# A change to a kernel

A Trainium2 kernel in raw Bass. Each change is traced through the code before it is run; then its result is given, and at the end why.

## The inputs

From the reference program:

~~~python
kernel_name = 'mk_adaln_d1_jaxref_r8_c98aa2'
~~~

The reference program's inputs, by name, type and shape:

~~~text
L0_attn_x: float32 [2, 2048, 128]
L0_attn_a_param: float32 [128]
L0_attn_w_in: float32 [8, 16, 16]
L0_attn_w_a: float32 [8, 16, 16]
L0_ffn_rw1: float32 [128, 512]
L0_ffn_rb1: float32 [512]
L0_ffn_rw2: float32 [512, 8]
L0_ffn_rb2: float32 [8]
L0_ffn_w1: float32 [8, 128, 512]
L0_ffn_b1: float32 [8, 512]
L0_ffn_w2: float32 [8, 512, 128]
L0_ffn_b2: float32 [8, 128]
L0_c: float32 [2, 128]
L0_wmod: float32 [128, 768]
~~~

## The kernel

This version passes the check below. Parts that the changes do not touch are left out, as marked.

~~~python
from contextlib import ExitStack
import concourse.bass as bass
from concourse import mybir
ALU = mybir.AluOpType
ACT = mybir.ActivationFunctionType
AX = mybir.AxisListType
F32 = mybir.dt.float32
BF16 = mybir.dt.bfloat16
F16 = mybir.dt.float16
I32 = mybir.dt.int32
U32 = mybir.dt.uint32
P = 128
EPS = 1e-5
GATE_FLOOR = 0.25
def adaln_block(nc, x, a_param, w_in, w_a, rw1, rb1, rw2, rb2, w1, b1, w2, b2, c, wmod, out):
    B, T, D = x.shape
    NH, HB, _ = w_in.shape
    HID = rw1.shape[1]
    NE = rw2.shape[1]
    TOK = B * T
    NT = TOK // P
    GT = 4
    G = GT * P
    NG = TOK // G
    GPB = NG // B
    HC = HID // P
    TOPK = 2
    HALVES = 2
    SL = HALVES * P
    REG = TOK + SL
    ROW = D + 2
    WE = HID + HC
    W2E = HC * D + 1
    U = 12
    EARLY = (GPB * G * TOPK - NE * (SL - 1)) // SL + 1
    MID = EARLY + (GPB * G * TOPK + NE * (SL - 1)) // SL - EARLY
    TILES = (TOPK * TOK + NE * (SL - 1)) // SL
    KT = TOK // SL
    LATE = TILES - EARLY
    NENT = 2 * NE
    assert D == P and HC == GT and B == 2 and NG == 8 and TILES >= 3 * U and EARLY == 9 and MID == 23
    x_t = x.rearrange("b (n p) d -> p (b n) d", p=P)
    out_t = out.rearrange("b (n p) d -> p (b n) d", p=P)
    with ExitStack() as ctx:
        def sb(name, shape, dt=F32):
            return ctx.enter_context(nc.sbuf_tensor(name, shape, dt))
# ... lines 47 to 49 left out
            return ctx.enter_context(nc.semaphore(name))
        sorted_rows = nc.dram_tensor("sorted_rows", [NE * REG + SL, ROW], F32)
        expert_out = nc.dram_tensor("expert_out", [TOPK * TOK, D], F32)
        xs = sb("xs", [P, NT, D])
        wx_bd = sb("wx_bd", [P, P])
# ... lines 55 to 60 stand in the diff
        NSB = HC + NE * HC + NE
        small = sb("small", [NSA, P])
        smallb = sb("smallb", [NSB, P])
        smallT = sb("smallT", [P, NSA])
        smallbT = sb("smallbT", [P, NSB])
        cT = smallT[:, 0:B]
        apar = smallT[:, B:B + 1]
        rb1_s = smallbT[:, 0:HC]
        b1_c = smallbT[:, HC:NSB - NE].rearrange("p (e h) -> p e h", h=HC)
        b2_c = smallbT[:, NSB - NE:NSB].unsqueeze(2)
# ... lines 71 to 75 left out
        gac = sb("gac", [P, 3, B])
        sbB = sb("sbB", [P, B, D])
        cbB = sb("cbB", [P, B, D])
        gbB = sb("gbB", [P, B, D])
        gbS = sb("gbS", [P, B, D])
# ... lines 81 to 87 stand in the diff
        ve1 = sb("ve1", [P, NT])
        rs1 = sb("rs1", [P, NT])
        st2 = sb("st2", [P, NT, 6])
        mv2 = sb("mv2", [P, NT, 2])
        ve2 = sb("ve2", [P, NT])
        rs2 = sb("rs2", [P, NT])
        shared = sb("shared", [P, U * SL])
        xn = shared[:, 0:2 * GT * D].rearrange("p (r j d) -> p r j d", r=2, d=D)
        ta = shared[:, 2 * G:4 * G].rearrange("p (r t) -> p r t", r=2)
        wmod_s = shared[:, 4 * G:4 * G + 6 * D]
        csil_b = shared[:, 4 * G + 6 * D:4 * G + 6 * D + B * P].rearrange("p (b t) -> p b t", b=B)
        yo = shared[:, :].rearrange("p (u n d) -> p u n d", u=U, d=D)
        hT = sb("hT", [P, TOK])
        tx = sb("tx", [P, TOK])
        av = sb("av", [P, TOK])
        qv = sb("qv", [P, TOK])
        yv = hT
        rows = sb("rows", [P, NT, TOPK, ROW])
        h2T = sb("h2T", [P, 2, G])
        hr = [z[:, 0:HC * G].rearrange("p (h t) -> p h t", h=HC) for z in (av, qv)]
# ... lines 108 to 114 stand in the diff
        mk = sb("mk", [P, 2, TOPK, GT, NE])
# ... lines 116 to 123 stand in the diff
        padr = sb("padr", [P, HALVES, ROW])
        kthr = sb("kthr", [1, NE, 2, KT])
        tauf = sb("tauf", [1, LATE])
        taus = sb("taus", [1, 2, LATE])
        taus2 = sb("taus2", [1, 2, LATE])
        one = sb("one", [1, NENT])
        cmpk = sb("cmpk", [1, NE, 2, KT])
# ... lines 131 to 142 left out
        pad_i = sb("pad_i", [1, NE], I32)
        xr = tx[:, 0:U * HALVES * ROW].rearrange("p (u n r) -> p u n r", u=U, n=HALVES)
        hsT = hT[:, 0:2 * HC * SL].rearrange("p (r h t) -> p r h t", r=2, h=HC)
# ... lines 146 to 149 left out
        y01 = [z[:, h * GPB * G + i * TOPK * G:h * GPB * G + (i + 1) * TOPK * G]
               .rearrange("p (k n d) -> p k n d", k=TOPK, d=D)
               for h in range(B) for z in (av, qv) for i in range(GPB // TOPK)]
        bank = [ps(f"bank{i}", [P, 512]) for i in range(8)]
        def sems(*names):
            return [sem(n) for n in names]
        s_x = sems(*(f"s_x{g}" for g in range(NG)))
        s_small, s_smallb, s_turnb, s_colsb, s_csb = sems("s_small", "s_smallb", "s_turnb", "s_colsb", "s_csb")
        s_wmod, s_wc, s_rw, s_w1, s_w2 = sems("s_wmod", "s_wc", "s_rw", "s_w1", "s_w2")
        s_zero, s_ident, s_const, s_wsel, s_wbd, s_turned, s_cols, s_absa, s_ecs, s_esp, s_cs = sems(
            "s_zero", "s_ident", "s_const", "s_wsel", "s_wbd", "s_turned", "s_cols", "s_absa", "s_ecs",
            "s_esp", "s_cs")
        s_modc, s_modb, s_modok, s_softp, s_modrow, s_dve = sems(
            "s_modc", "s_modb", "s_modok", "s_softp", "s_modrow", "s_dve")
# ... lines 164 to 172 stand in the diff
        s_xr = sems(*(f"s_xr{i}" for i in range(U)))
        s_txp, s_xT, s_w1t, s_w2t, s_l1, s_hs, s_l2, s_yT_e, s_yturn, s_yo, s_fin = sems(
            "s_txp", "s_xT", "s_w1t", "s_w2t", "s_l1", "s_hs", "s_l2", "s_yT_e", "s_yturn", "s_yo", "s_fin")
        s_out = sem("s_out")
        s_sc = sems(*(f"s_sc{i}" for i in range(U)))
        s_y01 = sems(*(f"s_y01_{g}" for g in range(NG)))
        rows_i = rows[:, :, :, :].bitcast(I32)
# ... lines 180 to 189 stand in the diff
            return slice(g * G, (g + 1) * G)
        def tiles(g):
            return slice(g * GT, (g + 1) * GT)
        PLAN = {
# ... lines 194 to 206 stand in the diff
                stats1:0 setup:0 norm1:0 setup2:0 soft:0 colsb:0 mods:0 stats1:1 csilb:0 stats1:2 norm1:1 stats1:3
                norm1:2 input:0 norm1:3 stats1:4 scan:0 norm1:4 stats1:5 input:1 resid:0 rowsA:0 input:2 norm1:5
                norm2:0 scan:1 input:3 scan:2 resid:1 scan:3 norm2:1 resid:2 consts:0 stats1:6 resid:3 norm2:2 top2:0
                norm1:6 place:0 input:4 input:5 scan:4 norm2:3 top2:1 stats1:7 place:1 resid:4 scan:5 norm1:7 top2:2
                norm2:4 resid:5 place:2 input:6 norm2:5 scan:6 top2:3 resid:6 place:3 input:7 table1:0 norm2:6 scan:7
                top2:4 resid:7 place:4 w1:0 norm2:7 w2:0 w1:1 xT:0 xT:1 top2:5 w1:2 place:5 table1b:0 rowsB:0 xT:2
                w2:1 w1:3 top2:6 xT:3 sc:0 place:6 w1:4 w2:2 xT:4 top2:7 w2:3 sc:1 place:7 xT:5 w1:5 sc:2 w2:4 w2:5
                xT:6 w1:6 sc:3 table2:0 xT:7 w1:7 w1:8 sc:4 w2:6 xT:8 sc:5 w2:7 w2:8 sc:6 w1:9 xT:9 xT:10 sc:7 w1:10
                xT:11 w1:11 w2:9 sc:8 w1:12 w2:10 w2:11 xT:12 sc:9""",
# ... lines 216 to 227 stand in the diff
                rstd2:3 send:0 send:1 rstd1:7 send:2 rstd2:4 send:3 rstd2:5 send:4 send:5 rstd2:6 send:6 send:7
                rstd2:7 send:8 send:9 send:10 send:11 send:12 send:13 send:14 send:15 scat:0 scat:1 scat:2 scat:3
                scat:4 scat:5 scat:6 scat:7 scat:8 scat:9 scat:10 scat:11 scat:12""",
        }
        PLAN = {engine: [(part.split(":")[0], int(part.split(":")[1])) for part in parts.split()]
# ... lines 233 to 236 left out
        READ = {"turn_x": s_hT, "turn_y": s_res, "turn_h": s_h2T}
        TURNS = [part for part in PLAN["tensor"] if part[0] in READ]
        DUAL = len([part for part in PLAN["tensor"][:PLAN["tensor"].index(("tx", 0))] if part[0] in READ])
# ... lines 240 to 242 left out
        def turn_bank(name, g):
            return bank[turn_slot(name, g)]
# ... lines 245 to 250 left out
        TILE_READ = {"tx": s_xT, "ty": s_yo}
        TILE_TURNS = [part for part in PLAN["tensor"] if part[0] in TILE_READ]
        def wait_tile_bank(pe, name, s):
            if not static(s) or (name, s) not in TILE_TURNS:
                if name == "tx":
# ... lines 256 to 287 left out
        def _(sp):
            sp.dma_start(xs[:, tiles(0), :], x_t[:, tiles(0), :]).then_inc(s_x[0], 16)
            sp.dma_start(wmod_s, wmod).then_inc(s_wmod, 16)
            for g in range(1, GPB):
# ... lines 292 to 298 stand in the diff
                sp.dma_start(w1_s[:, e * WE:e * WE + HID], w1[e]).then_inc(s_w1, 16)
                sp.dma_start(w2_s[:, e * W2E:e * W2E + HC * D].rearrange("p (c d) -> p c d", c=HC),
                             w2[e].rearrange("(c p) d -> p c d", p=P)).then_inc(s_w2, 16)
            def padding(row):
                sp.dma_start(sorted_rows[row, :].rearrange("(n p) r -> p n r", p=P),
                             padr[:, :, :]).then_inc(s_pad, 16)
            sp.wait_ge(s_const, 7)
            padding(slice(NE * REG, NE * REG + SL))
            def load(s, u):
                r = sp.value_load(tab[0:1, 0, bass.ds(s, 1)], min_val=0, max_val=NE * REG)
                if not (static(s) and s < U):
                    sp.wait_ge(s_sc[u], 16 * HALVES * (rounds(s, u) - 1))
                sp.dma_start(xr[:, u, :, :], sorted_rows[bass.ds(r, SL), :]
                             .rearrange("(n p) r -> p n r", p=P)).then_inc(s_xr[u], 16)
            def load_y(g):
                for k in range(TOPK):
                    sp.dma_start(y01[g][:, k, :, :],
                                 expert_out[k * TOK + g * G:k * TOK + (g + 1) * G, :]
                                 .rearrange("(n p) d -> p n d", p=P)).then_inc(s_y01[g], 16)
            sp.wait_ge(s_tab, 1)
            sp.wait_ge(s_disp[0], 16 * TOPK * GPB * GT)
            for s in range(EARLY):
                if s * HALVES * ROW + HALVES * ROW > GPB * G and s * HALVES * ROW <= GPB * G:
                    sp.wait_ge(s_y, NG)
                load(s, s % U)
            sp.wait_ge(s_pads, 1)
            for e in range(NE):
                padding(bass.ds(sp.value_load(pad_i[0:1, e:e + 1], min_val=e * REG, max_val=e * REG + TOK), SL))
            sp.wait_ge(s_tab, 2)
            sp.wait_ge(s_pad, 16 * (NE + 1))
            sp.wait_ge(s_disp[1], 16 * TOPK * GPB * GT)
            for s in range(EARLY, UNROLLED * U):
                load(s, s % U)
            def first_batch():
                landed(sp, MID - 1)
# ... lines 334 to 338 left out
            expert_steps(sp, load_and_y, TILES, first_batch)
            for g in range(TILES - LOOPS * U + 1, GPB):
                load_y(g)
            for g in range(GPB):
                sp.wait_ge(s_fin, g + 1)
                sp.dma_start(out_t[:, tiles(g), :], y01[g][:, 0, :, :]).then_inc(s_out, 16)
            landed(sp, TILES - 1)
            for g in range(GPB, NG):
                load_y(g)
        @block.gpsimd
        def _(pool):
# ... lines 350 to 355 stand in the diff
                p.affine_select(out=ident[:, :], in_=ident[:, :], compare_op=ALU.not_equal, fill=1.0,
                                base=0, pattern=[[-1, P]], channel_multiplier=1).then_inc(s_ident, 1)
            def blocks(_):
                pool.wait_ge(s_wc, 32)
                for w_c, w_bd in ((wx_c, wx_bd), (wa_c, wa_bd)):
                    blocks = w_bd[:, :].rearrange("p (h e) -> p h e", h=NH)
                    ins = p.affine_select(out=blocks, in_=w_c[:, :].unsqueeze(1).to_broadcast([P, NH, HB]),
# ... lines 363 to 369 left out
                                          pattern=[[HB, NH], [0, HB]], channel_multiplier=-1)
                ins.then_inc(s_wbd, 1)
            def rstd1(g):
                pool.wait_ge(s_var1, g + 1)
# ... lines 374 to 384 stand in the diff
                p.iota(iota_i[0:1, 256:256 + NE * 2 * KT], pattern=[[REG, NE], [SL - 1, 2], [SL, KT]], base=0,
                       channel_multiplier=0).then_inc(s_const, 1)
                for k in range(TOPK):
# ... lines 388 to 394 stand in the diff
                pool.wait_ge(s_var2, g + 1)
                p.tensor_tensor(rs2[:, tiles(g)], ve2[:, tiles(g)], half_neg[:, :], ALU.pow).then_inc(s_rstd2, 1)
            def dispatch(n):
                pool.wait_ge(s_slot, 2 * n // GT + 1)
                pool.wait_ge(s_dup, 2 * n // GT + 1)
                for t in (2 * n, 2 * n + 1):
                    for k in range(TOPK):
                        p.indirect_dma_start(
                            sorted_rows[:, :], bass.IndirectOffsetOnAxis(ap=sloti[:, k, t:t + 1], axis=0),
                            rows[:, t, k, :], None).then_inc(s_disp[t // (GPB * GT)], 16)
            last_row = pool.to_reg(TOPK * TOK - 1)
            def scatter(s):
                pool.wait_ge(s_yo, s + 1)
                for n in range(HALVES):
                    p.indirect_dma_start(
                        expert_out[:, :], bass.IndirectOffsetOnAxis(ap=xr_i[:, s % U, n, D + 1:D + 2], axis=0),
                        yo[:, s % U, n, :], None, bounds_check=last_row, oob_is_err=False).then_inc(s_sc[s % U], 16)
            run("gpsimd", {"ident": identity, "wsel": blocks, "rstd1": rstd1, "const": constants,
# ... lines 413 to 416 left out
        def _(act):
# ... lines 418 to 421 left out
            act.dma_start(smallb[0:HC, :], rb1.rearrange("(h p) -> h p", p=P)).then_inc(s_smallb, 16)
            act.dma_start(smallb[HC:NSB - NE, :], b1.rearrange("e (h p) -> (e h) p", p=P)).then_inc(s_smallb, 16)
# ... lines 424 to 430 left out
            def modulate(g):
# ... lines 432 to 434 left out
                b = g // GPB
                nc.scalar.activation(hT[:, cols(g)], turn_bank("turn_x", g)[:, :], ACT.Identity,
                                     bias=modc[:, 0, b:b + 1], scale=gac[:, 0, b:b + 1]).then_inc(s_hT, 1)
            def gates(g):
# ... lines 439 to 442 left out
                nc.scalar.activation(tx[:, cols(g)], bank[z][:, :], ACT.Tanh, scale=0.5)
                nc.scalar.activation(ta[:, g % 2, :], bank[z + 1][:, :], ACT.Tanh, scale=0.5).then_inc(s_ta, 1)
            def decay(g):
# ... lines 446 to 448 left out
                nc.scalar.activation(av[:, cols(g)], ta[:, g % 2, :], ACT.Exp, bias=softp[:, 6:7],
                                     scale=softp[:, 6:7])
                nc.scalar.activation(qv[:, cols(g)], ta[:, g % 2, :], ACT.Exp, bias=softp[:, 7:8],
                                     scale=softp[:, 7:8]).then_inc(s_exp, 1)
            def one_minus(g):
                act.wait_ge(s_exp, g + 1)
                nc.scalar.activation(qv[:, cols(g)], qv[:, cols(g)], ACT.Relu, bias=gac[:, 2, 0:1],
                                     scale=-0.25).then_inc(s_u, 1)
            def multiplier(g):
                act.wait_ge(s_u, g + 1)
                nc.scalar.activation(qv[:, cols(g)], qv[:, cols(g)], ACT.Sqrt).then_inc(s_m, 1)
            def router_copy(g):
                act.wait_ge(s_h2t, g + 1)
                if g >= 2:
                    act.wait_ge(s_rl1, HC * (g - 1))
                nc.scalar.copy(h2T[:, g % 2, :], turn_bank("turn_h", g)[:, :]).then_inc(s_h2T, 1)
            def duplicate(g):
                act.wait_ge(s_h2, g + 1)
                nc.scalar.copy(rows[:, tiles(g), 1, 0:D], rows[:, tiles(g), 0, 0:D]).then_inc(s_dup, 1)
            def router_silu(n):
                g, h = n // HC, n % HC
                if h == 0 and g == 0:
                    act.wait_ge(s_y, GPB)
                if h == 0 and g >= 2:
                    act.wait_ge(s_lg, g - 1)
# ... lines 474 to 479 stand in the diff
            def hidden(s, u):
                for q in range(2):
                    act.wait_ge(s_l1, 2 * s + q + 1)
                    if q == 0 and not (static(s) and s < 2):
                        act.wait_ge(s_l2, s - 1)
                    for h in (2 * q, 2 * q + 1):
                        ins = nc.scalar.activation(
                            hsT[:, u % 2, h, :], bank[4 + q][:, (h % 2) * SL:(h % 2 + 1) * SL],
                            ACT.Silu, bias=w1_t[:, u % 2, HID + h:HID + h + 1])
                    ins.then_inc(s_hs, 1)
            def bias_out(s, u):
                act.wait_ge(s_l2, s + 1)
                if not (static(s) and s < 2):
                    act.wait_ge(s_yturn, s - 1)
# ... lines 494 to 500 stand in the diff
                if not static(s) or s < TILES + 2:
                    bias_out(s - 2, (u - 2) % U)
                if not static(s) or s < TILES:
                    hidden(s, u)
            expert_steps(act, step, TILES + 2)
            for g in range(GPB, NG):
# ... lines 507 to 510 left out
        def _(dve):
            chain = [0]
            def link(ins):
                chain[0] += 1
                ins.then_inc(s_dve, 1)
                dve.wait_ge(s_dve, chain[0])
            v = nc.vector
            def stats(st, mv, ve, g, done):
# ... lines 519 to 524 left out
                v.tensor_scalar(ve[:, tiles(g)], mv[:, tiles(g), 1], EPS, None, ALU.add).then_inc(done, 1)
# ... lines 526 to 537 left out
            def setup(_):
                dve.wait_ge(s_turned, 1)
                v.tensor_copy(smallT[:, :], bank[7][:, 0:NSA]).then_inc(s_cols, 1)
                dve.wait_ge(s_cols, 1)
                v.scalar_tensor_tensor(softp[:, 0:1], apar, -1.0, apar, ALU.mult, ALU.max).then_inc(s_absa, 1)
            def silu_c(_):
                dve.wait_ge(s_ecs, 1)
                link(v.tensor_scalar(csil[:, 1, :], csil[:, 0, :], 1.0, None, ALU.add))
                link(v.reciprocal(csil[:, 2, :], csil[:, 1, :]))
                v.tensor_tensor(csil[:, 0, :], cT, csil[:, 2, :], ALU.mult).then_inc(s_cs, 1)
            def spread_c(_):
                dve.wait_ge(s_cs, 1)
                v.tensor_copy(csil_b[:, :, :], csil[:, 0, :].unsqueeze(2).to_broadcast([P, B, P])).then_inc(s_csb, 1)
            def columns_b(_):
                dve.wait_ge(s_turnb, 1)
                v.tensor_copy(smallbT[:, :], bank[7][:, 0:NSB]).then_inc(s_colsb, 1)
            def mod_columns(_):
                dve.wait_ge(s_modc, 1)
                link(v.tensor_copy(modc[:, :, :], bank[6][:, 0:6 * B].rearrange("p (i b) -> p i b", b=B)))
                v.memset(gac[:, 2, :], 0.25)
                v.tensor_scalar(gac[:, 0, :], modc[:, 1, :], 1.0, None, ALU.add).then_inc(s_modok, 1)
# ... lines 559 to 561 left out
                link(v.scalar_tensor_tensor(gac[:, 1, :], gac[:, 1, :], -1.0, modc[:, 2, :], ALU.add, ALU.mult))
            def softplus(_):
                dve.wait_ge(s_esp, 1)
                link(v.tensor_scalar(softp[:, 2:3], softp[:, 1:2], 2.0, None, ALU.add))
# ... lines 566 to 568 left out
                link(v.tensor_scalar(softp[:, 4:5], softp[:, 3:4], 1 / 17, 1 / 15, ALU.mult, ALU.add))
                for k in range(13, 0, -2):
                    link(v.tensor_scalar(softp[:, 4:5], softp[:, 4:5], softp[:, 3:4], 1 / k, ALU.mult, ALU.add))
                link(v.tensor_scalar(softp[:, 5:6], apar, 0.0, 0.5, ALU.max, ALU.mult))
                link(v.tensor_scalar(softp[:, 4:5], softp[:, 4:5], softp[:, 2:3], softp[:, 5:6], ALU.mult, ALU.add))
                v.tensor_scalar(softp[:, 6:7], softp[:, 4:5], -8.0, None, ALU.mult)
                v.tensor_scalar(softp[:, 7:8], softp[:, 4:5], -16.0, None, ALU.mult).then_inc(s_softp, 1)
            def gated_inputs(g):
                dve.wait_ge(s_ta, g + 1)
                v.scalar_tensor_tensor(tx[:, cols(g)], tx[:, cols(g)], 1.0, hT[:, cols(g)],
                                       ALU.add, ALU.mult).then_inc(s_in, 1)
            def scan(g):
                b = g // GPB
                dve.wait_ge(s_in, g + 1)
                dve.wait_ge(s_m, g + 1)
                link(v.scalar_tensor_tensor(tx[:, cols(g)], tx[:, cols(g)], gac[:, 1, b:b + 1], qv[:, cols(g)],
                                            ALU.mult, ALU.mult))
                if g % GPB:
                    dve.wait_ge(s_y, g)
                init = 0.0 if g % GPB == 0 else yv[:, g * G - 1:g * G]
                v.tensor_tensor_scan(yv[:, cols(g)], av[:, cols(g)], tx[:, cols(g)], init,
                                     ALU.mult, ALU.add).then_inc(s_y, 1)
            def residual(g):
                dve.wait_ge(s_yT, g + 1)
                v.tensor_tensor(xs[:, tiles(g), :], turn_bank("turn_y", g)[:, :].rearrange("p (n d) -> p n d", d=D),
                                xs[:, tiles(g), :], ALU.add).then_inc(s_res, 1)
                dve.wait_ge(s_res, g + 1)
            def ln2_norm(g):
                b = g // GPB
                dve.wait_ge(s_rstd2, g + 1)
                for j in range(GT):
                    t = g * GT + j
                    ins = v.scalar_tensor_tensor(rows[:, t, 0, 0:D], xs[:, t, :], mv2[:, t, 0:1], cbB[:, b, :],
                                                 ALU.subtract, ALU.mult)
                link(ins)
                for j in range(GT):
                    t = g * GT + j
                    ins = v.scalar_tensor_tensor(rows[:, t, 0, 0:D], rows[:, t, 0, 0:D], rs2[:, t:t + 1],
                                                 sbB[:, b, :], ALU.mult, ALU.add)
# ... lines 608 to 622 stand in the diff
                link(v.tensor_tensor(m, eid[:, :, :].unsqueeze(1).to_broadcast([P, TOPK, GT, NE]),
                                     bidf[:, :, :].unsqueeze(3).to_broadcast([P, TOPK, GT, NE]), ALU.is_equal))
                link(v.tensor_tensor(mboth[:, g, 1:, :], m[:, 0, :, :], m[:, 1, :, :], ALU.add))
                with nc.allow_low_precision(reason="whole numbers no larger than (NE - 1) * REG / P + NT"):
                    v.tensor_reduce(mboth[:, g + 1, 0, :], mboth[:, g, :, :].rearrange("p j e -> p e j"),
                                    AX.X, ALU.add).then_inc(s_mask, 1)
                dve.wait_ge(s_mask, g + 1)
            def place(g):
                dve.wait_ge(s_tdl, g + 1)
                v.tensor_scalar(rows[:, tiles(g), 0, D], tdl[:, g % 2, :], -0.5, 0.5, ALU.mult, ALU.add)
                v.tensor_scalar(rows[:, tiles(g), 1, D], tdl[:, g % 2, :], 0.5, 0.5, ALU.mult, ALU.add)
                dve.wait_ge(s_pos, g + 1)
                place_of = rank_bank(g).rearrange("p (j e) -> p j e", e=NE)
                for k in range(TOPK):
                    ins = v.tensor_tensor(picked[:, k, :, :], place_of, mk[:, g % 2, k, :, :], ALU.mult)
                link(ins)
                link(v.tensor_reduce(slotf[:, :, tiles(g)], picked[:, :, :, :], AX.X, ALU.add))
# ... lines 640 to 646 stand in the diff
                    v.tensor_scalar(cbB[:, b, :], m[:, D:2 * D], 1.0, None, ALU.add)
                    v.tensor_scalar(gbS[:, b, :], m[:, 2 * D:3 * D], 0.0, 2.0, ALU.is_ge, ALU.mult)
                    ins = v.tensor_copy(gbB[:, b, :], m[:, 2 * D:3 * D])
                ins.then_inc(s_modrow, 1)
                dve.wait_ge(s_modrow, 1)
            def gate_rows(_):
                link(v.scalar_tensor_tensor(gbB[:, :, :], gbB[:, :, :], -1.0, gbB[:, :, :], ALU.mult, ALU.max))
                link(v.tensor_scalar(gbB[:, :, :], gbB[:, :, :], GATE_FLOOR, None, ALU.max))
                link(v.scalar_tensor_tensor(gbB[:, :, :], gbS[:, :, :], -1.0, gbB[:, :, :], ALU.add, ALU.mult))
            def constants(_):
                dve.wait_ge(s_const, 5)
                dve.wait_ge(s_colsb, 1)
                v.tensor_copy(w2_s[:, :].rearrange("p (e w) -> p e w", e=NE)[:, :, HC * D:W2E], b2_c)
# ... lines 660 to 665 left out
                v.tensor_copy(kthr[:, :, :, :].rearrange("p e f k -> p (e f k)"), iota_i[0:1, 256:256 + NE * 2 * KT])
                v.memset(one[:, :], 1.0)
                v.memset(val1[:, 1, :], 1.0)
                v.memset(base[:, NENT:NENT + 1], float(4 * NE * REG))
# ... lines 670 to 675 stand in the diff
                residual(g)
# ... lines 677 to 683 stand in the diff
                link(v.tensor_tensor_scan(upto[:, 0:NE], one[:, 0:NE], full[:, :, 1], 0.0, ALU.mult, ALU.add))
                link(v.tensor_tensor(cmpt[:, 0:EARLY, 0:NE], tauf[:, 0:EARLY].unsqueeze(2).to_broadcast([1, EARLY, NE]),
                                     upto[:, 0:NE].unsqueeze(1).to_broadcast([1, EARLY, NE]), ALU.is_ge))
                link(v.tensor_tensor(cmpu[:, :, 0:EARLY, 0:NE],
                                     cmpt[:, 0:EARLY, 0:NE].unsqueeze(1).to_broadcast([1, 2, EARLY, NE]),
                                     val1[:, :, :].unsqueeze(2).to_broadcast([1, 2, EARLY, NE]), ALU.mult))
                link(v.tensor_reduce(tf[:, :, 0:EARLY], cmpu[:, :, 0:EARLY, 0:NE], AX.X, ALU.add))
                v.tensor_tensor(tab[:, :, 0:EARLY], tf[:, :, 0:EARLY], taus[:, :, 0:EARLY], ALU.add).then_inc(s_tab, 1)
                dve.wait_ge(s_tab, 1)
            def entries(_):
                link(v.scalar_tensor_tensor(taken[:, :], upto[:, 0:NE], -1.0, full[:, :, 1], ALU.mult, ALU.add))
                link(v.tensor_scalar(taken[:, :], taken[:, :], float(EARLY), 0.0, ALU.add, ALU.max))
                link(v.tensor_tensor(taken[:, :], taken[:, :], full[:, :, 1], ALU.min))
                v.tensor_tensor(nent[:, 0:NE], full[:, :, 0], taken[:, :], ALU.subtract)
                v.scalar_tensor_tensor(base[:, 0:NE], taken[:, :], float(SL), ereg[:, :], ALU.mult, ALU.add)
                link(v.scalar_tensor_tensor(base[:, NE:NENT], full[:, :, 0], float(SL), ereg[:, :], ALU.mult, ALU.add))
                v.tensor_scalar(taus2[:, 0, :], taus[:, 0, :], base[:, 0:1], None, ALU.add)
# ... lines 701 to 708 stand in the diff
                link(v.tensor_tensor_scan(upto[:, :], one[:, :], nent[:, :], 0.0, ALU.mult, ALU.add))
                v.scalar_tensor_tensor(val2[:, 0, :], nent[:, :], -float(SL), dbase[:, :], ALU.mult, ALU.add)
                link(v.tensor_tensor(cmpt[:, :, :], tauf[:, :].unsqueeze(2).to_broadcast([1, LATE, NENT]),
                                     upto[:, :].unsqueeze(1).to_broadcast([1, LATE, NENT]), ALU.is_ge))
                link(v.tensor_tensor(cmpu[:, :, :, :], cmpt[:, :, :].unsqueeze(1).to_broadcast([1, 2, LATE, NENT]),
                                     val2[:, :, :].unsqueeze(2).to_broadcast([1, 2, LATE, NENT]), ALU.mult))
                link(v.tensor_reduce(tf[:, :, :], cmpu[:, :, :, :], AX.X, ALU.add))
                link(v.tensor_tensor(tf[:, :, :], tf[:, :, :], taus2[:, :, :], ALU.add))
# ... lines 717 to 720 left out
            def take_x(s, u):
# ... lines 722 to 724 left out
                v.tensor_copy(xT[:, u % 2, :], bank[1][:, 0:SL]).then_inc(s_xT, 1)
# ... lines 726 to 739 left out
            def scale_y(s, u):
# ... lines 741 to 745 left out
                v.tensor_tensor(yo[:, u, :, :], bank[1][:, 0:SL].rearrange("p (n d) -> p n d", n=HALVES),
                                xr[:, u, :, D:D + 1].to_broadcast([P, HALVES, D]), ALU.mult).then_inc(s_yo, 1)
# ... lines 748 to 754 left out
            def combine(g):
                b = g // GPB
                dve.wait_ge(s_y01[g], 16 * TOPK)
                f0 = y01[g][:, 0, :, :]
                link(v.tensor_tensor(f0, f0, y01[g][:, 1, :, :], ALU.add))
                link(v.tensor_tensor(f0, f0, gbB[:, b, :].unsqueeze(1).to_broadcast([P, GT, D]), ALU.mult))
                v.tensor_tensor(f0, f0, xs[:, tiles(g), :], ALU.add).then_inc(s_fin, 1)
            def step(s, u):
# ... lines 763 to 768 left out
                if static(s) and s - LOOPS * U < GPB:
                    combine(s - LOOPS * U)
            expert_steps(dve, step, TILES + 2)
            for g in range(GPB, NG):
                combine(g)
        @block.tensor
        def _(pe):
            t = nc.tensor
            def transpose_group(dst, src):
                for j in range(GT):
                    ins = t.transpose(dst[:, j * P:(j + 1) * P], src(j), ident[:, :])
                return ins
            def small_turn(_):
                pe.wait_ge(s_ident, 1)
                pe.wait_ge(s_small, 32)
                t.transpose(bank[7][:, 0:NSA], small[:, :], ident[0:NSA, 0:NSA]).then_inc(s_turned, 1)
            def biases_turn(_):
                pe.wait_ge(s_cols, 1)
                pe.wait_ge(s_smallb, 48)
                t.transpose(bank[7][:, 0:NSB], smallb[:, :], ident[0:NSB, 0:NSB]).then_inc(s_turnb, 1)
            def modulation(_):
                pe.wait_ge(s_cs, 1)
                pe.wait_ge(s_wmod, 16)
                for i in range(6):
                    ins = t.matmul(bank[6][:, i * B:(i + 1) * B], wmod_s[:, i * D:(i + 1) * D], csil[:, 0, :],
                                   start=True, stop=True)
                ins.then_inc(s_modc, 1)
            def modulation_rows(_):
                pe.wait_ge(s_modok, 1)
                pe.wait_ge(s_csb, 1)
                pe.wait_ge(s_colsb, 1)
# ... lines 800 to 808 stand in the diff
                wait_turn_bank(pe, "turn_x", g)
                transpose_group(turn_bank("turn_x", g), lambda j: xn[:, g % 2, j, :]).then_inc(s_xnT, 1)
            def gate_products(g):
                if g == 0:
                    pe.wait_ge(s_wbd, 1)
                pe.wait_ge(s_hT, g + 1)
                if g >= 2:
                    pe.wait_ge(s_ta, g - 1 if g < GPB else g)
                z = gate_bank(g)
                t.matmul(bank[z][:, :], wx_bd[:, :], hT[:, cols(g)], start=True, stop=True)
                t.matmul(bank[z + 1][:, :], wa_bd[:, :], hT[:, cols(g)], start=True, stop=True).then_inc(s_z, 1)
            def y_transpose(g):
                pe.wait_ge(s_y, g + 1)
                wait_turn_bank(pe, "turn_y", g)
                transpose_group(turn_bank("turn_y", g),
                                lambda j: yv[:, g * G + j * P:g * G + (j + 1) * P]).then_inc(s_yT, 1)
            def h2_transpose(g):
                pe.wait_ge(s_h2, g + 1)
                wait_turn_bank(pe, "turn_h", g)
                transpose_group(turn_bank("turn_h", g), lambda j: rows[:, g * GT + j, 0, 0:D]).then_inc(s_h2t, 1)
            def router(n):
                g, h = n // HC, n % HC
                if n == 0:
                    pe.wait_ge(s_rw, 48)
                    pe.wait_ge(s_ta, GPB - 1)
                if h == 0:
                    pe.wait_ge(s_h2T, g + 1)
                if n >= 2:
                    pe.wait_ge(s_hr, n - 1)
                t.matmul(bank[2 + n % 2][:, :], rw1_s[:, h * P:(h + 1) * P], h2T[:, g % 2, :],
                         start=True, stop=True).then_inc(s_rl1, 1)
            def logits(g):
# ... lines 841 to 854 stand in the diff
                if g >= 1:
                    pe.wait_ge(s_slot, g)
                t.matmul(rank_bank(g), before[:, :], mboth[:, g, 1:, :].rearrange("p j e -> p (j e)"),
                         start=True, stop=False)
                for i in range(GT):
                    ins = t.matmul(rank_bank(g)[:, i * NE:GT * NE].rearrange("p (j e) -> p j e", e=NE), ones_h[:, :],
                                   mboth[:, g, i, :].unsqueeze(1).to_broadcast([P, GT - i, NE]),
                                   start=False, stop=(i == GT - 1))
# ... lines 863 to 870 stand in the diff
                for n in range(HALVES):
                    ins = t.transpose(bank[1][:, n * P:(n + 1) * P], xr[:, u, n, 0:D], ident[:, :])
                ins.then_inc(s_txp, 1)
            def layer1(s, u):
# ... lines 875 to 878 left out
                for h in range(HC):
                    if h % 2 == 0 and not (static(s) and s < 1):
                        pe.wait_ge(s_hs, 2 * (s - 1) + h // 2 + 1)
                    ins = t.matmul(bank[4 + h // 2][:, (h % 2) * SL:(h % 2 + 1) * SL],
# ... lines 883 to 885 left out
            def layer2(s, u):
# ... lines 887 to 892 left out
                for h in range(HC):
                    ins = t.matmul(bank[7][:, 0:SL], w2_t[:, u % 2, h * D:(h + 1) * D], hsT[:, u % 2, h, :],
                                   start=(h == 0), stop=(h == HC - 1))
                ins.then_inc(s_l2, 1)
            def turn_out(s, u):
                pe.wait_ge(s_yT_e, s + 1)
                wait_tile_bank(pe, "ty", s)
                for n in range(HALVES):
                    ins = t.transpose(bank[1][:, n * P:(n + 1) * P], yT[:, u % 2, n * P:(n + 1) * P], ident[:, :])
# ... lines 902 to 908 stand in the diff
                if not static(s) or s + 1 < TILES:
                    turn_rows(s + 1, (u + 1) % U)
                if not static(s) or s < TILES:
                    layer1(s, u)
# ... lines 913 to 937 left out
~~~

## The check

Each version is built for the chip and then run in the instruction-level simulator with its race detector on. The run must end, and the outputs must be finite and agree with the reference within bounds. A version can fail by a data race, a semaphore race, a deadlock, NaN or inf, wrong values, a read of memory that it has not written, or a refusal by the build. The simulator fills memory that was never written with NaN and refuses most reads of bytes that still belong to an earlier tile.

## Change 1, to the kernel above

~~~diff
--- before.py
+++ after.py
@@ -55,6 +55,10 @@
         wa_bd = sb("wa_bd", [P, P])
         rw1_s = sb("rw1_s", [P, HID])
         rw2_s = sb("rw2_s", [P, HC, NE])
+        rw2_q = sb("rw2_q", [P, HC, P // HC])
+        rb2_c = sb("rb2_c", [P, 1])
+        fold = sb("fold", [P, NE])
+        lgq = sb("lgq", [P, G])
         w1_s = sb("w1_s", [P, NE * WE])
         w2_s = sb("w2_s", [P, NE * W2E])
         NSA = B + 1
@@ -81,7 +85,6 @@
         ident = sb("ident", [P, P])
         before = sb("before", [P, P], F16)
         ones_h = sb("ones_h", [P, P], F16)
-        ones_row = sb("ones_row", [1, P])
         half_neg = sb("half_neg", [P, GT])
         st1 = sb("st1", [P, NT, 6])
         mv1 = sb("mv1", [P, NT, 2])
@@ -108,7 +111,6 @@
         iota_i = sb("iota_i", [P, 512], I32)
         eid = sb("eid", [P, GT, NE])
         ereg = sb("ereg", [1, NE])
-        lg = sb("lg", [P, GT, NE])
         best = sb("best", [P, GT, 8])
         bidx = sb("bidx", [P, GT, 8], U32)
         bidf = sb("bidf", [P, TOPK, GT])
@@ -116,8 +118,6 @@
         mboth = sb("mboth", [P, NG + 1, 1 + GT, NE], F16)
         dlt = sb("dlt", [P, 2, GT])
         tdl = sb("tdl", [P, 2, GT])
-        rb2_row = sb("rb2_row", [1, NE])
-        rb2_b = sb("rb2_b", [P, NE])
         picked = sb("picked", [P, TOPK, GT, NE])
         slotf = sb("slotf", [P, TOPK, NT])
         sloti = sb("sloti", [P, TOPK, NT], I32)
@@ -164,9 +164,9 @@
         s_var1, s_rstd1, s_xn, s_xnT, s_hT, s_z, s_ta, s_exp, s_u, s_m, s_y, s_yT = sems(
             "s_var1", "s_rstd1", "s_xn", "s_xnT", "s_hT", "s_z", "s_ta", "s_exp", "s_u", "s_m", "s_y", "s_yT")
         s_in = sem("s_in")
-        s_res, s_var2, s_rstd2, s_h2, s_h2t, s_h2T, s_dup, s_rl1, s_hr, s_lg, s_lgc, s_mask, s_pos = sems(
+        s_res, s_var2, s_rstd2, s_h2, s_h2t, s_h2T, s_dup, s_rl1, s_hr, s_lg, s_lgc, s_mask, s_pos, s_lp, s_lgq, s_quart = sems(
             "s_res", "s_var2", "s_rstd2", "s_h2", "s_h2t", "s_h2T", "s_dup", "s_rl1", "s_hr", "s_lg", "s_lgc",
-            "s_mask", "s_pos")
+            "s_mask", "s_pos", "s_lp", "s_lgq", "s_quart")
         s_dlt, s_tdl, s_slot, s_cnt, s_tab, s_pads, s_pad = sems(
             "s_dlt", "s_tdl", "s_slot", "s_cnt", "s_tab", "s_pads", "s_pad")
         s_disp = sems("s_disp0", "s_disp1")
@@ -180,10 +180,12 @@
         padr_i = padr[:, :, :].bitcast(I32)
         xr_i = xr.bitcast(I32)
         block = ctx.enter_context(nc.Block())
+        def logit_bank(g):
+            return bank[7 if g < GPB else 6][:, 0:GT * NE]
         def rank_bank(g):
-            return bank[7][:, 0:GT * NE] if g < GPB else bank[6][:, GT * NE:2 * GT * NE]
-        def counted():
-            return bank[6][:, 2 * GT * NE:2 * GT * NE + NE]
+            return bank[7 if g < GPB else 6][:, GT * NE:2 * GT * NE]
+        def counted(n):
+            return bank[7 - n][:, 2 * GT * NE:2 * GT * NE + NE]
         def gate_bank(g):
             return 2 + 2 * (g % 2) if g < GPB else 4
         def cols(g):
@@ -194,13 +196,13 @@
             "tensor": """
                 turnc:0 turnb:0 turn_x:0 mod:0 gates:0 turn_x:1 gates:1 turn_x:2 turn_x:3 gates:2 turn_y:0 modrow:0
                 gates:3 turn_x:4 turn_h:0 gates:4 turn_y:1 turn_x:5 router:0 turn_y:2 router:1 gates:5 router:2
-                turn_h:1 router:3 router:4 turn_y:3 logits:0 router:5 turn_h:2 router:6 router:7 rank:0 router:8
-                turn_x:6 router:9 logits:1 router:10 turn_h:3 router:11 turn_y:4 rank:1 gates:6 logits:2 router:12
-                turn_y:5 router:13 turn_x:7 router:14 rank:2 router:15 gates:7 turn_h:4 logits:3 router:16 turn_y:6
-                router:17 turn_h:5 router:18 rank:3 router:19 router:20 count:0 router:21 logits:4 router:22 turn_h:6
-                router:23 turn_y:7 router:24 router:25 rank:4 router:26 router:27 logits:5 tx:0 turn_h:7 tx:1 l1:0
-                router:28 tx:2 rank:5 l2:0 router:29 l1:1 logits:6 tx:3 router:30 l1:2 router:31 ty:0 rank:6 l2:1
-                logits:7 tx:4 l1:3 ty:1 l2:2 rank:7 tx:5 l1:4 ty:2 l2:3 tx:6 l1:5 ty:3 count:1 l2:4 tx:7 l1:6 ty:4
+                turn_h:1 router:3 router:4 turn_y:3 logits:0 fold:0 router:5 turn_h:2 router:6 router:7 rank:0 router:8
+                turn_x:6 router:9 logits:1 fold:1 router:10 turn_h:3 router:11 turn_y:4 rank:1 gates:6 logits:2 fold:2 router:12
+                turn_y:5 router:13 turn_x:7 router:14 rank:2 router:15 gates:7 turn_h:4 logits:3 fold:3 router:16 turn_y:6
+                router:17 turn_h:5 router:18 rank:3 router:19 router:20 count:0 router:21 logits:4 fold:4 router:22 turn_h:6
+                router:23 turn_y:7 router:24 router:25 rank:4 router:26 router:27 logits:5 fold:5 tx:0 turn_h:7 tx:1 l1:0
+                router:28 tx:2 rank:5 l2:0 router:29 l1:1 logits:6 fold:6 tx:3 router:30 l1:2 router:31 ty:0 rank:6 l2:1
+                logits:7 fold:7 tx:4 l1:3 ty:1 l2:2 rank:7 tx:5 l1:4 ty:2 l2:3 tx:6 l1:5 ty:3 count:1 l2:4 tx:7 l1:6 ty:4
                 l2:5 tx:8 l1:7 ty:5 l2:6 l1:8 ty:6 l2:7 tx:9 tx:10 l1:9 ty:7 l2:8 tx:11 l1:10 ty:8 l2:9 tx:12 l1:11
                 ty:9 l2:10""",
             "vector": """
@@ -216,12 +218,12 @@
             "scalar": """
                 ecs:0 esp:0 modulate:0 tanh:0 decay:0 modulate:1 clamp:0 mult:0 modulate:2 tanh:1 decay:1 clamp:1
                 modulate:3 tanh:2 decay:2 tanh:3 decay:3 mult:1 modulate:4 clamp:2 mult:2 clamp:3 copy:0 mult:3 tanh:4
-                decay:4 modulate:5 silu:0 silu:1 silu:2 copy:1 clamp:4 silu:3 mult:4 silu:4 dup:0 dup:1 tanh:5 silu:5
-                copy:2 silu:6 share:0 silu:7 decay:5 silu:8 modulate:6 silu:9 silu:10 dup:2 clamp:5 share:1 copy:3
-                silu:11 mult:5 tanh:6 decay:6 dup:3 silu:12 clamp:6 silu:13 modulate:7 share:2 silu:14 silu:15 mult:6
-                tanh:7 copy:4 dup:4 decay:7 silu:16 silu:17 share:3 copy:5 silu:18 clamp:7 silu:19 silu:20 mult:7
-                silu:21 copy:6 silu:22 silu:23 silu:24 share:4 silu:25 silu:26 copy:7 hid:0 dup:5 dup:6 silu:27
-                silu:28 share:5 hid:1 silu:29 dup:7 yb:0 silu:30 share:6 silu:31 yb:1 hid:2 hid:3 share:7 yb:2 hid:4
+                decay:4 modulate:5 silu:0 silu:1 silu:2 copy:1 clamp:4 silu:3 lgq:0 mult:4 silu:4 dup:0 dup:1 tanh:5 silu:5
+                copy:2 silu:6 share:0 silu:7 lgq:1 decay:5 silu:8 modulate:6 silu:9 silu:10 dup:2 clamp:5 share:1 copy:3
+                silu:11 lgq:2 mult:5 tanh:6 decay:6 dup:3 silu:12 clamp:6 silu:13 modulate:7 share:2 silu:14 silu:15 lgq:3 mult:6
+                tanh:7 copy:4 dup:4 decay:7 silu:16 silu:17 share:3 copy:5 silu:18 clamp:7 silu:19 lgq:4 silu:20 mult:7
+                silu:21 copy:6 silu:22 silu:23 silu:24 share:4 silu:25 lgq:5 silu:26 copy:7 hid:0 dup:5 dup:6 silu:27
+                silu:28 share:5 lgq:6 hid:1 silu:29 dup:7 yb:0 silu:30 share:6 silu:31 lgq:7 yb:1 hid:2 hid:3 share:7 yb:2 hid:4
                 yb:3 hid:5 yb:4 hid:6 yb:5 hid:7 yb:6 hid:8 yb:7 hid:9 yb:8 hid:10 yb:9 hid:11""",
             "gpsimd": """
                 ident:0 rstd1:0 const:0 wsel:0 rstd1:1 rstd1:2 rstd1:3 rstd1:4 rstd1:5 rstd2:0 rstd2:1 rstd2:2 rstd1:6
@@ -292,7 +294,8 @@
                 sp.dma_start(xs[:, tiles(g), :], x_t[:, tiles(g), :]).then_inc(s_x[g], 16)
             sp.dma_start(rw1_s[:, :], rw1).then_inc(s_rw, 16)
             sp.dma_start(rw2_s[:, :, :], rw2.rearrange("(c p) e -> p c e", p=P)).then_inc(s_rw, 16)
-            sp.dma_start(rb2_row[:, :], rb2.rearrange("(a e) -> a e", a=1)).then_inc(s_rw, 16)
+            sp.wait_ge(s_zero, 2)
+            sp.dma_start(rb2_c[0:NE, :], rb2.rearrange("(e a) -> e a", a=1)).then_inc(s_rw, 16)
             for g in range(GPB, NG):
                 sp.dma_start(xs[:, tiles(g), :], x_t[:, tiles(g), :]).then_inc(s_x[g], 16)
             for e in range(NE):
@@ -350,6 +353,7 @@
             p = nc.gpsimd
             def identity(_):
                 p.memset(ident[:, :], 0.0).then_inc(s_zero, 1)
+                p.memset(rb2_c[:, :], 0.0).then_inc(s_zero, 1)
                 p.memset(half_neg[:, :], -0.5).then_inc(s_const, 1)
                 pool.wait_ge(s_const, 1)
                 pool.wait_ge(s_zero, 1)
@@ -374,11 +378,11 @@
                 p.tensor_tensor(rs1[:, tiles(g)], ve1[:, tiles(g)], half_neg[:, :], ALU.pow).then_inc(s_rstd1, 1)
             def constants(_):
                 p.memset(before[:, :], 1.0).then_inc(s_zero, 1)
-                pool.wait_ge(s_zero, 2)
+                pool.wait_ge(s_zero, 3)
                 p.affine_select(out=before[:, :], in_=before[:, :], compare_op=ALU.is_gt, fill=0.0,
                                 base=0, pattern=[[1, P]], channel_multiplier=-1).then_inc(s_const, 1)
                 p.memset(ones_h[:, :], 1.0).then_inc(s_const, 1)
-                p.memset(ones_row[:, :], 1.0).then_inc(s_const, 1)
+                p.memset(rw2_q[:, :, :], 0.0).then_inc(s_const, 1)
                 p.iota(iota_i[:, 0:GT * NE], pattern=[[0, GT], [1, NE]], base=0, channel_multiplier=0)
                 p.iota(iota_i[0:1, 64:64 + LATE], pattern=[[1, LATE]], base=0, channel_multiplier=0)
                 p.iota(iota_i[0:1, 128:128 + LATE], pattern=[[SL, LATE]], base=0, channel_multiplier=0)
@@ -388,7 +392,7 @@
                     ins = p.iota(rows_i[:, :, k, D + 1], pattern=[[P, NT]], base=k * TOK, channel_multiplier=1)
                 ins.then_inc(s_const, 1)
                 p.memset(padr[:, :, :], 0.0).then_inc(s_zero, 1)
-                pool.wait_ge(s_zero, 3)
+                pool.wait_ge(s_zero, 4)
                 p.iota(padr_i[:, :, D + 1], pattern=[[P, HALVES]], base=TOPK * TOK,
                        channel_multiplier=1).then_inc(s_const, 1)
             def rstd2(g):
@@ -474,6 +478,11 @@
                 act.wait_ge(s_rl1, n + 1)
                 nc.scalar.activation(hr[g % 2][:, h, :], bank[2 + n % 2][:, :], ACT.Silu,
                                      bias=rb1_s[:, h:h + 1]).then_inc(s_hr, 1)
+            def gather_logits(g):
+                act.wait_ge(s_lp, g + 1)
+                if g >= 1:
+                    act.wait_ge(s_lg, g)
+                nc.scalar.activation(lgq[:, :], bank[6][:, :], ACT.Identity, bias=rb2_c[:, :]).then_inc(s_lgq, 1)
             def second_share(g):
                 act.wait_ge(s_dlt, g + 1)
                 nc.scalar.activation(tdl[:, g % 2, :], dlt[:, g % 2, :], ACT.Tanh, scale=0.5).then_inc(s_tdl, 1)
@@ -494,7 +503,7 @@
                 nc.scalar.activation(yT[:, u % 2, :], bank[7][:, 0:SL], ACT.Identity,
                                      bias=w2_t[:, u % 2, HC * D:W2E]).then_inc(s_yT_e, 1)
             run("scalar", {"ecs": exp_c, "esp": exp_a, "modulate": modulate, "tanh": gates, "decay": decay,
-                           "clamp": one_minus, "mult": multiplier, "copy": router_copy, "dup": duplicate, "silu": router_silu,
+                           "clamp": one_minus, "mult": multiplier, "copy": router_copy, "dup": duplicate, "silu": router_silu, "lgq": gather_logits,
                            "share": second_share, "hid": lambda s: hidden(s, s % U),
                            "yb": lambda s: bias_out(s, s % U)})
             def step(s, u):
@@ -608,15 +617,14 @@
                 ins.then_inc(s_h2, 1)
             def top2(g):
                 dve.wait_ge(s_lg, g + 1)
-                v.tensor_tensor(lg[:, :, :], bank[6][:, 0:GT * NE].rearrange("p (j e) -> p j e", e=NE),
-                                rb2_b[:, :].unsqueeze(1).to_broadcast([P, GT, NE]), ALU.add).then_inc(s_lgc, 1)
-                dve.wait_ge(s_lgc, g + 1)
+                lg = logit_bank(g).rearrange("p (j e) -> p j e", e=NE)
                 for j in range(GT):
                     ins = v.max(best[:, j, :], lg[:, j, :])
                 link(ins)
                 for j in range(GT):
                     ins = v.max_index(bidx[:, j, :], best[:, j, :], lg[:, j, :])
-                link(ins)
+                ins.then_inc(s_lgc, 1)
+                dve.wait_ge(s_lgc, g + 1)
                 v.tensor_tensor(dlt[:, g % 2, :], best[:, :, 1], best[:, :, 0], ALU.subtract).then_inc(s_dlt, 1)
                 link(v.tensor_copy(bidf[:, :, :], bidx[:, :, 0:TOPK].rearrange("p j k -> p k j")))
                 m = mk[:, g % 2, :, :, :]
@@ -640,7 +648,6 @@
                 v.tensor_copy(sloti[:, :, tiles(g)], slotf[:, :, tiles(g)]).then_inc(s_slot, 1)
             def mod_rows(_):
                 dve.wait_ge(s_modb, 1)
-                v.tensor_copy(rb2_b[:, :], bank[6][:, 3 * D:3 * D + NE])
                 for b in range(B):
                     m = bank[6 + b]
                     v.tensor_copy(sbB[:, b, :], m[:, 0:D])
@@ -670,6 +677,12 @@
                 link(v.memset(val2[:, 1, :], 1.0))
                 v.memset(val2[:, 1, NE - 1:NE], float(1 - NE))
                 v.memset(val2[:, 1, NENT - 1:NENT], 0.0)
+                dve.wait_ge(s_ident, 1)
+                dve.wait_ge(s_rw, 48)
+                link(v.tensor_tensor(fold[:, :], ident[:, 0:NE], ident[:, P // HC:P // HC + NE], ALU.add))
+                for h in range(2, HC):
+                    link(v.tensor_tensor(fold[:, :], fold[:, :], ident[:, h * (P // HC):h * (P // HC) + NE], ALU.add))
+                v.tensor_copy(rw2_q[:, :, 0:NE], rw2_s[:, :, :]).then_inc(s_quart, 1)
                 v.tensor_scalar(mboth[:, 0, 0, :], eid[:, 0, :], float(REG // P), None, ALU.mult)
                 link(v.tensor_scalar(ereg[:, :], eid[0:1, 0, :], float(REG), None, ALU.mult))
             def residual_stats(g):
@@ -677,7 +690,7 @@
                 stats(st2, mv2, ve2, g, s_var2)
             def early_table(_):
                 dve.wait_ge(s_cnt, 1)
-                link(v.tensor_tensor(cmpk[:, :, :, :], bank[7][0:1, 0:NE].unsqueeze(2).unsqueeze(3)
+                link(v.tensor_tensor(cmpk[:, :, :, :], counted(0)[0:1, :].unsqueeze(2).unsqueeze(3)
                                      .to_broadcast([1, NE, 2, KT]), kthr[:, :, :, :], ALU.is_gt))
                 link(v.tensor_reduce(full[:, :, :], cmpk[:, :, :, :], AX.X, ALU.add))
                 link(v.tensor_scalar(val1[:, 0, :], full[:, :, 1], -float(SL), float(REG), ALU.mult, ALU.add))
@@ -701,8 +714,8 @@
                 link(v.tensor_tensor(dbase[:, :], base[:, 1:NENT + 1], base[:, 0:NENT], ALU.subtract))
             def late_table(_):
                 dve.wait_ge(s_cnt, 2)
-                v.tensor_copy(pad_i[:, :], counted()[0:1, :]).then_inc(s_pads, 1)
-                link(v.tensor_tensor(cmpk[:, :, 0, :], counted()[0:1, :].unsqueeze(2).to_broadcast([1, NE, KT]),
+                v.tensor_copy(pad_i[:, :], counted(1)[0:1, :]).then_inc(s_pads, 1)
+                link(v.tensor_tensor(cmpk[:, :, 0, :], counted(1)[0:1, :].unsqueeze(2).to_broadcast([1, NE, KT]),
                                      kthr[:, :, 0, :], ALU.is_gt))
                 link(v.tensor_reduce(nent[:, NE:NENT], cmpk[:, :, 0, :], AX.X, ALU.add))
                 link(v.tensor_tensor(nent[:, NE:NENT], nent[:, NE:NENT], full[:, :, 0], ALU.subtract))
@@ -800,9 +813,6 @@
                 for b in range(B):
                     ins = t.matmul(bank[6 + b][:, 0:3 * D], csil_b[:, b, :], wmod_s[:, 3 * D:6 * D],
                                    start=True, stop=True)
-                pe.wait_ge(s_rw, 48)
-                pe.wait_ge(s_const, 5)
-                ins = t.matmul(bank[6][:, 3 * D:3 * D + NE], ones_row[:, :], rb2_row[:, :], start=True, stop=True)
                 ins.then_inc(s_modb, 1)
             def xn_transpose(g):
                 pe.wait_ge(s_xn, g + 1)
@@ -841,14 +851,22 @@
                 pe.wait_ge(s_hr, HC * (g + 1))
                 if g == 0:
                     pe.wait_ge(s_modrow, 1)
+                    pe.wait_ge(s_quart, 1)
                 else:
-                    pe.wait_ge(s_lgc, g)
-                if g > GPB:
+                    pe.wait_ge(s_lgq, g)
+                    if g > GPB:
+                        pe.wait_ge(s_slot, g)
+                for h in range(HC):
+                    part = slice(h * (P // HC), (h + 1) * (P // HC))
+                    ins = t.matmul(bank[6][part, :], rw2_q[:, h, :], hr[g % 2][:, h, :], start=True, stop=True)
+                ins.then_inc(s_lp, 1)
+            def fold_logits(g):
+                pe.wait_ge(s_lgq, g + 1)
+                if g >= 1:
                     pe.wait_ge(s_slot, g)
                 for j in range(GT):
-                    for h in range(HC):
-                        ins = t.matmul(bank[6][:, j * NE:(j + 1) * NE], hr[g % 2][:, h, j * P:(j + 1) * P],
-                                       rw2_s[:, h, :], start=(h == 0), stop=(h == HC - 1))
+                    ins = t.matmul(logit_bank(g)[:, j * NE:(j + 1) * NE], lgq[:, j * P:(j + 1) * P], fold[:, :],
+                                   start=True, stop=True)
                 ins.then_inc(s_lg, 1)
             def ranks(g):
                 pe.wait_ge(s_mask, g + 1)
@@ -863,8 +881,7 @@
                 ins.then_inc(s_pos, 1)
             def count(n):
                 pe.wait_ge(s_slot, (n + 1) * GPB)
-                to = bank[7][:, 0:NE] if n == 0 else counted()
-                t.matmul(to, ones_h[:, :], mboth[:, (n + 1) * GPB, 0, :], start=True, stop=True).then_inc(s_cnt, 1)
+                t.matmul(counted(n), ones_h[:, :], mboth[:, (n + 1) * GPB, 0, :], start=True, stop=True).then_inc(s_cnt, 1)
             def turn_rows(s, u):
                 pe.wait_ge(s_xr[u], 16 * rounds(s, u))
                 wait_tile_bank(pe, "tx", s)
@@ -902,7 +919,7 @@
                 ins.then_inc(s_yturn, 1)
             run("tensor", {"turnc": small_turn, "turnb": biases_turn, "mod": modulation, "modrow": modulation_rows,
                            "turn_x": xn_transpose, "gates": gate_products, "turn_y": y_transpose,
-                           "turn_h": h2_transpose, "router": router, "logits": logits, "rank": ranks, "count": count,
+                           "turn_h": h2_transpose, "router": router, "logits": logits, "fold": fold_logits, "rank": ranks, "count": count,
                            "tx": lambda s: turn_rows(s, s % U), "l1": lambda s: layer1(s, s % U),
                            "l2": lambda s: layer2(s, s % U), "ty": lambda s: turn_out(s, s % U)})
             def step(s, u):
~~~

### Trace

1. Hunks in order.
- Buffers: rw2_q [128,4,32], rb2_c [128,1], fold [128,8] and lgq [128,512] arrive; ones_row, lg, rb2_row and rb2_b go.
- Semaphores s_lp, s_lgq and s_quart are added.
- logit_bank and rank_bank are columns 0:32 and 32:64 of bank 7 (g<4) or bank 6. counted(n) is columns 64:72 of bank 7-n.
- Plans gain fold:g (PE) and lgq:g (ACT).
- SP waits s_zero 2, then loads rb2_c.
- Pool: one more s_zero memset; rw2_q's memset replaces ones_row's.
- ACT: gather_logits.
- DVE: top2 reads PSUM directly; mod_rows loses a copy; constants builds fold and rw2_q; the tables read counted(n).
- PE: modrow loses two waits and a matmul; logits is split by column tile; fold_logits is new; count uses counted(n).

2. Sizes. EARLY == 9 gives (4096-255·NE)//256+1 = 9, so NE=8. HC=4, G=512, P//HC=32. The net SBUF growth is about 2596-704 = 1.9 KB per partition. The total cannot be formed, since several allocations are left out. Semaphores come to about 120 against the 256 on the core, of which some are reserved.

3. Pool counts. s_zero: ident 1, rb2_c 2, before 3, padr 4; the waits are 1, 2 (SP), 3 and 4. Could `pool.wait_ge(s_zero, 1)` pass on rb2_c's memset instead of ident's? Both come from one strict FIFO queue, ident's first, and `pool.wait_ge(s_const, 1)` stands on half_neg, issued after both. s_const: half_neg 1, before 2, ones_h 3, rw2_q 4, thresholds 5, row ids 6, padr 7. DVE's wait of 5 covers rw2_q and SP's wait of 7 is unchanged.

4. rb2_c. The memset is followed by SP's wait and the [8,1] DMA, the third s_rw increment. ACT has no s_rw wait of its own. Path: DVE `dve.wait_ge(s_rw, 48)`, then s_quart, then PE `pe.wait_ge(s_quart, 1)`, then s_lp, then ACT `act.wait_ge(s_lp, g + 1)`. All 128 rows are written: 0:8 by the DMA, the rest zero.

5. Waits lost with modrow: s_rw 48 and s_const 5. rw1_s has its own `pe.wait_ge(s_rw, 48)` in router 0. before and ones_h are read by ranks after s_mask, which DVE raises after consts:0, and that waits s_const 5. rw2_q and fold come through s_quart. `ins` in modrow is now the b=1 matmul, the last in PE order. Covered.

6. Constants on DVE. fold = ident[:,0:8] + ident[:,32:40], then h=2 adds 64:72 and h=3 adds 96:104; each is linked, after `dve.wait_ge(s_ident, 1)`. The linked fold is complete before the rw2_q copy raises s_quart. Columns 8:32 of each rw2_q slice stay zero.

7. Arithmetic and legality. logits: the lhsT is [128,32], rhs [128,512], output bank[6][32h:32h+32, 0:512], one bank, starts 0/32/64/96. The Trainium skill's TensorE page accepts these column tiles, and its PSUM page makes a zero region per bank × quadrant, so four start=True matmuls do not disturb one another. All 128 partitions get written. ACT adds rb2 in rows 0:8 only, once. fold then gives [128 tokens, 8] = sum over h of row 32h+e, plus bias: the old logits. max reads 8 PSUM elements, fp32, one PSUM input; max_index takes best from SBUF. The reads are legal.

8. top2 ordering: the last max is linked before max_index; the last max_index raises s_lgc and DVE waits g+1, so dlt and bidf read finished data. s_lgc's former PE waiter is gone; what protects the logit region now is asked in step 9.

9. Banks.
- logits:0 on bank 6: s_modrow covers the modulation rows of banks 6 and 7.
- logits 1..4 overwrite bank 6: the reader is lgq(g-1), closed by `pe.wait_ge(s_lgq, g)`.
- fold:1 writes bank 7 while place:0 may read ranks there: `pe.wait_ge(s_slot, g)` = 1 closes it, and place:0 follows top2:0's reads.
- logits:5 overwrites all of bank 6, including logits and ranks of group 4: s_slot 5 means place:4 is done. Groups 6 and 7 likewise.
- fold:4 writes bank 6 after ACT's read: s_lgq 5.
- rank(g) beside top2(g)'s reads: s_mask.
- count:0 writes bank 7 columns 64:72 after s_slot 4; early_table reads after s_cnt. l2:0 later takes bank 7, and its tile load sits behind `sp.wait_ge(s_tab, 1)`, raised after that read.
- count:1 follows s_slot 8, with logits:7 past.

10. lgq single buffer: ACT rewrites for g≥1 after s_lg g, fold(g-1)'s completion. hr[g%2]: silu of g≥2 waits s_lg g-1, now raised by fold(g-2), which is after logits(g-2).

11. Deadlock, first trips. ACT halts at lgq:0 after silu:3. PE before logits:0 needs silu:2 (router:4), tanh:4 (gates:5) and s_y 4 for turn_y:3, which needs mult:3, already passed. consts:0 on DVE follows resid:2 and turn_y:2. logits:0 needs s_hr 4 = silu:3. fold:0 needs lgq:0. fold:1 needs place:0, thus rank:0 (earlier on PE) and share:0 (before silu:7 and lgq:1). No cycle.

12. Middle. fold:2 needs place:1; share:1 precedes lgq:2, rank:1 precedes logits:2, input:5 has tanh:5. fold:3 needs place:2 behind resid:5; turn_y:5, rank:2 and share:2 all precede. logits:4 comes after router:21, needing s_hr 20 = silu:19, right before lgq:4. fold:4 needs s_slot 4, already demanded by count:0. logits:5 comes after router:27, needing silu:25, right before lgq:5; place:4 needs share:4 and turn_y:7, both earlier.

13. Last. logits:6 needs place:5: DVE first does xT:1, top2:5 and w1:2, for which tx:1, fold:5 and l1:0 are earlier; share:5 precedes lgq:6; l1:1 needs hid:0. silu:28 needs s_lg 6 = fold:5. logits:7 needs place:6 behind xT:3 and sc:0: tx:3 and ty:0 are earlier on PE, and yb:0 and share:6 precede lgq:7; l2:1 needs hid:1, also earlier. The queues advance. Waits inside wait_turn_bank, layer2 and wait_tile_bank are left out and unchanged.

14. Weighing. No fault is found in printed lines. The riskiest new access is the full-bank write of bank 6 by logits for g≥5 over logits and ranks DVE reads; `pe.wait_ge(s_slot, g)` closes it, and `pe.wait_ge(s_lgq, g)` closes the ACT side. What remains is the unseen SBUF total and the builder's treatment of a column tile at partition 96. The forecast is that the version passes.

Verdict before the run: it passes the check (chance of passing: 85 in 100).

### Result

The version passed the check.

## Why change 1 passed

A near version deadlocked:

~~~text
DeadlockException: Deadlock detected!
simulate(): machine quiescent with 33 timeline(s) still parked — deadlock:
  core 0 I-1380: parked on SemWait { wait: SyncWait { sync_type: semaphore, id: 161, ant_name: Some("s_lp"), wait_mode: sem_ge_imm, wait_value: Some(7), wait_reg: None }, receive_overhead_ns: 4 }
  core 0 I-214: parked on SemWait { wait: SyncWait { sync_type: semaphore, id: 169, ant_name: Some("s_pads"), wait_mode: sem_ge_imm, wait_value: Some(1), wait_reg: None }, receive_overhead_ns: 0 }
[cut]
~~~

From that version to this one:

~~~diff
--- before.py
+++ after.py
@@ -223,6 +223,6 @@
                 silu:11 lgq:2 mult:5 tanh:6 decay:6 dup:3 silu:12 clamp:6 silu:13 modulate:7 share:2 silu:14 silu:15 lgq:3 mult:6
                 tanh:7 copy:4 dup:4 decay:7 silu:16 silu:17 share:3 copy:5 silu:18 clamp:7 silu:19 lgq:4 silu:20 mult:7
-                silu:21 copy:6 silu:22 silu:23 silu:24 share:4 silu:25 lgq:5 silu:26 copy:7 hid:0 dup:5 dup:6 silu:27 lgq:6
-                silu:28 share:5 hid:1 silu:29 dup:7 yb:0 silu:30 share:6 silu:31 lgq:7 yb:1 hid:2 hid:3 share:7 yb:2 hid:4
+                silu:21 copy:6 silu:22 silu:23 silu:24 share:4 silu:25 lgq:5 silu:26 copy:7 hid:0 dup:5 dup:6 silu:27
+                silu:28 share:5 lgq:6 hid:1 silu:29 dup:7 yb:0 silu:30 share:6 silu:31 lgq:7 yb:1 hid:2 hid:3 share:7 yb:2 hid:4
                 yb:3 hid:5 yb:4 hid:6 yb:5 hid:7 yb:6 hid:8 yb:7 hid:9 yb:8 hid:10 yb:9 hid:11""",
             "gpsimd": """
~~~

The place where it could most easily break is the scalar queue around group 6. `lgq:6` waits `act.wait_ge(s_lp, g + 1)`, that is 7, raised by `logits:6`. `logits:6` waits `pe.wait_ge(s_slot, g)`, value 6, raised by `place:5`. `place:5` waits `dve.wait_ge(s_tdl, g + 1)`, value 6, raised on the scalar engine by `share:5`. The plan line `silu:28 share:5 lgq:6` puts `share:5` first, so the loop stays open. `share:5` itself needs only `top2:5`, hence `fold:5`, which `lgq:5` already feeds. `silu:28` needs `s_lg` 6, also from `fold:5`.

The near version had `silu:27 lgq:6` and then `silu:28 share:5`. There `lgq:6` held the in-order scalar queue in front of the `share:5` on which it depended. The message's wait on `s_lp` with value 7 is exactly `lgq:6`. The wait on `s_pads` with value 1 is SP, downstream of `late_table`, which needs `count:1` and so `place:7`.

The deciding rule comes from the code's waits and plan order, with the strict FIFO of the ScalarE queue from the Trainium skill's TensorE page. The bank 6 overwrite is separately ordered by `s_slot` and `s_lgq`. Chip behaviour is not run.

The trace in hindsight. The forecast was right. Step 13 decided it: `logits:6` needs `place:5`, and "share:5 precedes lgq:6"; that is the very order the near version broke. Step 9 closes the bank 6 and 7 reuse. Recounted: NE = 8, 2596 - 704 = 1892 bytes, `s_rw` reaching 48, and `s_hr` 28 from `silu:27` all hold. The result settles, for builder and simulator, the two doubts of step 14: the SBUF total and the column tile at partition 96. Steps 11 to 13 rested partly on left-out waits in `wait_turn_bank`, `wait_tile_bank` and `layer2`, as step 13 says.

To carry over. When a new part with a wait is placed in a fixed per-engine order, follow its wait through the other engines back to its own queue, and check that every part it depends on there stands earlier.
